# A change to a kernel

A Trainium2 kernel in raw Bass. Each change is traced through the code before it is run; then its result is given, and at the end why.

## The inputs

From the reference program:

~~~python
kernel_name = 'mk_decoder_postln_d2_seqx_r8_3a3897'
~~~

The reference program's inputs, by name, type and shape:

~~~text
x: float32 [32, 128, 128]
ctx_1024: float32 [32, 77, 128]
mask_Bx1x1xS2_if1: int32 [32, 1, 1, 77]
L0_attn_w_q: float32 [16, 64, 128]
L0_attn_w_k: float32 [16, 64, 128]
L0_attn_w_v: float32 [16, 64, 128]
L0_attn_w_o: float32 [128, 1024]
L0_xattn_Wq: float32 [128, 128]
L0_xattn_bq: float32 [128]
L0_xattn_Wk: float32 [128, 128]
L0_xattn_bk: float32 [128]
L0_xattn_Wv: float32 [128, 128]
L0_xattn_bv: float32 [128]
L0_xattn_Wo: float32 [128, 128]
L0_xattn_bo: float32 [128]
L0_xattn_w1: float32 [64, 3]
L0_xattn_b1: float32 [64]
L0_xattn_w2: float32 [64, 64]
L0_xattn_b2: float32 [64]
L0_xattn_w3: float32 [1, 64]
L0_xattn_b3: float32 [1]
L0_ffn_router_w: float32 [8, 128]
L0_ffn_expert_weights: float32 [8, 128, 128]
L1_attn_in_proj_w: float32 [512, 128]
L1_attn_conv_w: float32 [256, 1, 4]
L1_attn_conv_b: float32 [256]
L1_attn_x_proj_w: float32 [96, 256]
L1_attn_dt_proj_w: float32 [256, 64]
L1_attn_dt_proj_b: float32 [256]
L1_attn_A_log: float32 [256, 16]
L1_attn_D: float32 [256]
L1_attn_out_proj_w: float32 [128, 256]
L1_xattn_Wv: float32 [8, 8]
L1_xattn_Wk: float32 [8, 8]
L1_xattn_Wq: float32 [8, 8]
L1_xattn_Wo: float32 [128, 128]
L1_xattn_bo: float32 [128]
L1_ffn_gate_w: float32 [8, 128]
L1_ffn_w1: float32 [8, 128, 128]
L1_ffn_b1: float32 [8, 128]
L1_ffn_w2: float32 [8, 128, 128]
L1_ffn_b2: float32 [8, 128]
L1_ffn_w3: float32 [8, 128, 128]
L1_ffn_b3: float32 [8, 128]
L1_ffn_sw1: float32 [256, 128]
L1_ffn_sw2: float32 [256, 128]
L1_ffn_sw3: float32 [128, 256]
~~~

## The kernel

This version passes the check below. Parts that the changes do not touch are left out, as marked.

~~~python
from contextlib import ExitStack
import concourse.bass as bass
from concourse import mybir
F32 = mybir.dt.float32
BF16 = mybir.dt.bfloat16
I32 = mybir.dt.int32
ALU = mybir.AluOpType
ACT = mybir.ActivationFunctionType
X = mybir.AxisListType.X
P = 128
B = 32
G = 4
NG = B // G
W = G * P
SC = 77
# ... lines 16 to 18 left out
E = 8
DI, NS, DR, KC = 256, 16, 64, 4
LOG_T_MIN, LOG_T_MAX = -2.302585092994046, 2.302585092994046
def stage_memory(nc, memory):
    return lambda name, shape, dtype=F32: memory.enter_context(nc.sbuf_tensor(name, shape, dtype))
class Core:
    pass
# ... lines 26 to 34 stand in the diff
        dve.bn_stats(c.bn[:, j, :], c.resid[:, j, :])
    dve.drain()
    for j in range(G):
# ... lines 38 to 40 left out
def tail_dve_norm(c, dve, n):
    dve.wait_ge(c.rstd_done, n + 1)
    dve.wait_ge(c.y_stored, (n + 1) * 16)
    if not c.last:
        dve.wait_ge(c.y_transposed, n + 1)
    for j in range(G):
        last = dve.tensor_scalar(c.ys[:, j, :], c.resid[:, j, :], c.meanvar[:, j, 0:1], c.rstd[:, j:j + 1],
                                 ALU.subtract, ALU.mult)
    last.then_inc(c.y_normed, 1)
# ... lines 50 to 55 left out
def tail_pe(c, pe, n, bank):
    if c.last:
        return
    pe.wait_ge(c.y_normed, n + 1)
    for j in range(G):
        last = pe.transpose(bank[:, j * P:(j + 1) * P], c.ys[:, j, :], c.w["ident"][:, :])
    last.then_inc(c.y_transposed, 1)
def tail_act(c, act, n, bank):
# ... lines 64 to 125 stand in the diff
    S = 2 * G
    VARIANCE, RSTD, NORM, TAIL = 1, 2, 2, 4
    sem, bank = c.sem, c.bank
    memory = ExitStack()
    sb = stage_memory(nc, memory)
# ... lines 131 to 161 left out
    with nc.Block() as block:
# ... lines 163 to 166 left out
        def _(pool):
            def normalise(g, s, half):
                q = 2 * s + half
                pool.wait_ge(sum_inverted, g * (2 * S) + (q + 1))
                pool.tensor_tensor(probs[:, q % 4, :, :], probs[:, q % 4, :, :],
                                   row_inv[:, q % 4, :].unsqueeze(2).broadcast_to([P, 4, P]),
                                   ALU.mult).then_inc(normed, 1)
# ... lines 174 to 182 left out
        def _(pe):
            def project(g, j, ch):
                t = g * (G * CH) + (j * CH + ch)
                if ch == 0 and j % G == 0:
                    pe.wait_ge(c.xTs_loaded, (g + n0 + j // G + 1) * 16)
# ... lines 188 to 199 left out
            def scores(g, s):
# ... lines 201 to 205 left out
                for half in range(2):
                    mask = pe.matmul(out[half][:, :], c.ident16[:, :], c.causal16[:, :], start=True, stop=False)
                if s == 2 * (G - 1):
                    mask.then_inc(c.xTs_used, 1)
                for m in range(4):
                    for half in range(2):
                        rows, hp = slice(64 * half, 64 * half + 64), 4 * (s % 2) + m
# ... lines 213 to 225 left out
            def times_v(g, s):
# ... lines 227 to 231 left out
                for m in range(4):
                    for half in range(2):
                        rows, h = slice(64 * half, 64 * half + 64), 8 * (s % 2) + 2 * m + half
# ... lines 235 to 272 left out
            def first():
# ... lines 274 to 277 left out
        def _(act):
# ... lines 279 to 333 left out
            def first():
# ... lines 335 to 339 left out
        def _(dve):
# ... lines 341 to 350 left out
            def invert_sum(g, s, half):
# ... lines 352 to 355 left out
                dve.reciprocal(row_inv[:, q % 4, :], row_sum[:, half, :]).then_inc(sum_inverted, 1)
# ... lines 357 to 371 left out
def cross_attention(c, nc, stage):
    n0 = c.n0
    tempered = stage == 1
    w = {k[3:]: v for k, v in c.w.items() if k.startswith("x0_" if tempered else "x1_")}
    NC = 4
    HC = XH // NC
    QF = HC * XD
# ... lines 379 to 383 left out
    sem, bank = c.sem, c.bank
    memory = ExitStack()
    sb = stage_memory(nc, memory)
    pre = f"s{stage}_"
# ... lines 388 to 396 left out
    score_banks = c.psum[:, 0:4, 0:HC * SC].rearrange("p q (m t) -> p q m t", m=HC)
# ... lines 398 to 406 left out
    if tempered:
# ... lines 408 to 422 left out
        inv_t_ready, scaled = sem(pre + "inv_t_ready"), sem(pre + "scaled")
        v_bias = w["bv"]
    else:
        SCALE = float(P) ** -0.5
        mask_int = sb(pre + "mask_int", [P, B * SC], I32)
        key_bias = sb(pre + "key_bias", [P, B, SC], BF16)
# ... lines 429 to 434 stand in the diff
    def entries_of(k):
        if k < 0:
            return FRONT
        out = []
        for j in range(G):
            turns = there(k, j, TURN)
            out += [f"turn{j}_0", f"turn{j}_1", f"turn{j}_2"] if turns else []
            side = [x for x in SIDE[j] if (1 <= k <= NG if x.startswith("mlp") else k + 1 < NG)]
            out += side[:1] + ([f"turn{j}_3"] if turns else []) + side[1:]
        return out
    class Body:
        def __init__(self, k, g, base):
            self.k, self.g, self.base, self.order = k, g, base, entries_of(k)
            self.former = entries_of(k - 1)
        def number(self, name):
            return self.base + self.order.index(name)
        def slot(self, name):
            return (len(self.before()) + self.order.index(name)) % 2
        def before(self):
            return sum((entries_of(k) for k in range(-1, self.k)), [])
        def number_before(self, name):
            return self.base + (self.former.index(name) - len(self.former))
        def at(self, j, lag=0):
            return self.g * G + (j - lag)
        def sides(self, j):
            return [x for x in SIDE[j] if x in self.order]
        def tail(self, j, when):
            return self.g - when[0] + n0 if j == when[1] and 0 <= self.k - when[0] < NG else None
    def run(fori, first, body):
        first()
        base = len(FRONT)
        for k in range(3):
            body(Body(k, k, base))
            base += len(entries_of(k))
        step = len(entries_of(3))
        with fori(0, 2) as r:
            for i in range(2):
                body(Body(3 + i, r * 2 + (3 + i), base + r * (2 * step) + i * step))
        base += 4 * step
        for k in range(7, LAST + 1):
            body(Body(k, k, base))
            base += len(entries_of(k))
# ... lines 477 to 530 stand in the diff
        @block.gpsimd
        def _(pool):
            def spread_keys(i, slot, j):
                pool.wait_ge(scores_done, i + 2)
                pool.tensor_tensor(keys[:, j, :, :], k_sb[:, slot, j, :].unsqueeze(1).broadcast_to([P, HC, SC]),
                                   own_head, ALU.mult).then_inc(keys_done, 1)
# ... lines 537 to 543 left out
            def scale(at, j):
                i, slot, own = at.at(j, EXP), (at.k + (j - EXP) // G) % 2, (j - EXP) % G
                pool.wait_ge(pv_done, i + 5)
                pool.tensor_tensor(probs[:, own, :, :], raw[:, slot * G + own, :, :],
                                   inv_t[:, own, :].unsqueeze(2).broadcast_to([P, XH, SC]),
                                   ALU.mult).then_inc(scaled, 1)
            def normalise(i, j):
                pool.wait_ge(sum_inverted, i + 1)
                inverse = row_inv[:, j, :].unsqueeze(2).broadcast_to([P, XH, SC])
                pool.tensor_tensor(probs[:, j, :, :], probs[:, j, :, :], inverse, ALU.mult).then_inc(normed, 1)
            def statistics(g, slot):
                pool.wait_ge(sums_inverted, g + 1)
                pool.wait_ge(inv_t_ready, g + 1)
                pool.tensor_tensor(square[:, :, :], sum2[:, slot * G:(slot + 1) * G, :], inv1[:, :, :], ALU.mult)
                pool.tensor_tensor(qk_heads[:, :, :], qk_sum[:, :].unsqueeze(2).broadcast_to([P, G, XH]),
                                   c.w["head_of"][:, :].unsqueeze(1).broadcast_to([P, G, XH]), ALU.mult)
# ... lines 560 to 567 stand in the diff
                for j in range(2):
                    spread_keys(j, 0, j)
            def body(at):
                for j in range(G):
                    if tempered and there(at.k, j, EXP):
                        if (j - EXP) % G == 0:
                            pool.wait_ge(inv_t_ready, at.g + ((j - EXP) // G + 2))
                        scale(at, j)
                    if tempered and j == 0 and 1 <= at.k <= NG:
                        statistics(at.g - 1, (at.k - 1) % 2)
                    if there(at.k, j, -2):
                        if j == 2:
                            pool.wait_ge(ring_free, at.number("k") + 3)
                        spread_keys(at.at(j, -2), (at.k + (j + 2) // G) % 2, (j + 2) % G)
                    if there(at.k, j, VALUES):
                        if j == VALUES:
                            pool.wait_ge(ring_free, at.number_before("v") + 3)
                        spread_values(at.at(j, VALUES), (at.k + (j - VALUES) // G) % 2, (j - VALUES) % G)
                    if (n := at.tail(j, BIASED)) is not None:
                        add_bias(n)
                    if there(at.k, j, EXP):
                        normalise(at.at(j, EXP), (j - EXP) % G)
                    if (n := at.tail(j, RESIDUAL)) is not None:
                        tail_pool(c, pool, n)
# ... lines 592 to 598 left out
        def _(pe):
            def entry(number):
                pe.wait_ge(ring_free, number + 1)
            def scores(at, j):
                i = at.at(j)
                if j == 0:
# ... lines 605 to 611 stand in the diff
                queries = (qT if tempered else xT2)[:, at.k % 2, columns]
                if not tempered:
                    bias = key_bias[:, bass.ds(i, 1), :].broadcast_to([P, HC, SC])
                    for q in range(NC):
                        pe.matmul(score_banks[:, q, :, :], c.ident16[:, :], bias, start=True, stop=False)
                for q in range(NC):
                    rows = slice(q * QF, (q + 1) * QF)
                    last = pe.matmul(score_banks[:, q, :, :], queries[rows, :], keys[rows, j, :, :],
                                     start=tempered, stop=True)
                last.then_inc(scores_done, 1)
            def project(g, name, number, slot):
# ... lines 623 to 637 stand in the diff
                    pe.matmul(out[:, 0:G * SC], w["wk"][:, :] if tempered else w_qk[:, :], c.ctxTs[:, :],
                              start=True, stop=True).then_inc(ring_done, 1)
            def temperature_layer(at, layer):
# ... lines 641 to 650 left out
                else:
                    pe.wait_ge(ring_free, at.number(f"mlp{layer - 1}") + 3)
                    rows, weight, source = ((64, w["w1"], feats), (P, w["w2"], hidden1), (P, w["w3"], hidden2))[layer - 1]
# ... lines 654 to 665 left out
            def times_v(at, j):
# ... lines 667 to 671 left out
                if j == (TAIL[1] + 1) % G and at.k >= min(turned, 3):
                    pe.wait_ge(c.yT_copied, at.g + (n0 + 2 - turned))
# ... lines 674 to 678 left out
            def project_out(at, j):
                i, own = at.at(j, TURN + 1), (j - TURN - 1) % G
                pe.wait_ge(outT_copied, i + 2)
                if own == 0:
                    pe.wait_ge(c.resid_done, at.g + ((j - TURN - 1) // G + n0 + 1))
                pe.matmul(c.y_bank[:, own * P:(own + 1) * P], heads_outT[:, (j - TURN - 1) % 2, :], w["wo"][:, :],
                          start=True, stop=True).then_inc(out_done, 1)
            def first():
                for i, name in enumerate(FRONT):
                    project(0, name, i, i % 2)
            def body(at):
                def side(name):
                    if name.startswith("mlp"):
                        temperature_layer(at, int(name[3:]))
                    else:
                        project(at.g + 1, name, at.number(name), at.slot(name))
                for j in range(G):
                    turns, values = there(at.k, j, TURN), there(at.k, j, TURN + 1)
                    if there(at.k, j):
                        scores(at, j)
                    if turns:
                        turn(at, j, 0)
                        turn(at, j, 1)
                    if values:
                        times_v(at, j)
                    if turns:
                        turn(at, j, 2)
                    for name in at.sides(j)[:1]:
                        side(name)
                    if turns:
                        turn(at, j, 3)
                    for name in at.sides(j)[1:]:
                        side(name)
                    if values:
                        project_out(at, j)
                    if (n := at.tail(j, TAIL)) is not None and not c.last:
                        pe.wait_ge(outT_copied, at.at(j, TURN + 1) + 2 if values else B + 1)
                        if not values:
                            pe.wait_ge(c.yT_copied, n + 1)
                        tail_pe(c, pe, n, pv_bank)
            pe.wait_ge(zeros_set, 1)
            if not tempered:
                pe.matmul(pv_bank[:, 0:P], w["wk"][:, :], w["wq"][:, :], start=True, stop=True).then_inc(w_qk_done, 1)
# ... lines 722 to 725 left out
        def _(act):
# ... lines 727 to 733 left out
            def exp(at, j):
                i, own = at.at(j, EXP), (j - EXP) % G
                if tempered:
                    act.wait_ge(scaled, i + 9)
# ... lines 738 to 758 left out
            def temperature_layer(at, layer):
                src = ring_bank[at.slot(f"mlp{layer}")]
                act.wait_ge(ring_done, at.number(f"mlp{layer}") + 1)
                out, rows, func, bias = ((feats, 3, ACT.Identity, w["feat_bias"]), (hidden1, 64, ACT.Gelu, w["b1"]),
                                         (hidden2, 64, ACT.Gelu, w["b2"]), (log_t, P, ACT.Identity, w["b3"]))[layer]
                act.activation(out[:, :], src[0:rows, 0:G * XH], func, bias=bias[:, 0:1]).then_inc(ring_free, 1)
            def inverse_temperature(g):
                act.wait_ge(clipped, g + 1)
                act.wait_ge(scaled, g * G + 8)
                act.activation(inv_t[:, :, :].rearrange("p j h -> p (j h)"), clip_t[:, :], ACT.Exp, scale=-1.0)\
                    .then_inc(inv_t_ready, 1)
            def copy_turn(at, j, k):
# ... lines 771 to 774 left out
                act.activation(probsT[0:SC, (j - TURN) % 2, k * HC:(k + 1) * HC, :], src, ACT.Copy).then_inc(ring_free, 1)
            def copy_outT(at, j):
# ... lines 777 to 779 left out
                act.activation(heads_outT[:, (j - TURN - 1) % 2, :], pv_bank[:, 0:P], ACT.Copy).then_inc(outT_copied, 1)
            def first():
                for i, name in enumerate(FRONT):
                    take(0, 0, name, i, i % 2)
            def body(at):
                def side(name):
                    if name.startswith("mlp"):
                        temperature_layer(at, int(name[3:]))
                    else:
                        take(at.g + 1, (at.k + 1) % 2, name, at.number(name), at.slot(name))
                for j in range(G):
                    turns, values = there(at.k, j, TURN), there(at.k, j, TURN + 1)
                    if turns:
                        copy_turn(at, j, 0)
                        copy_turn(at, j, 1)
                    if there(at.k, j, EXP):
                        exp(at, j)
                    if values:
                        copy_outT(at, j)
                    if turns:
                        copy_turn(at, j, 2)
                    for name in at.sides(j)[:1]:
                        side(name)
                    if turns:
                        copy_turn(at, j, 3)
                    for name in at.sides(j)[1:]:
                        side(name)
                    if tempered and there(at.k, j):
                        first_exp(at, j)
                    if tempered and j == 1 and 1 <= at.k <= NG:
                        inverse_temperature(at.g - 1)
                    if (n := at.tail(j, TAIL)) is not None:
                        tail_act(c, act, n, pv_bank)
# ... lines 813 to 816 left out
            if not tempered:
                act.wait_ge(w_qk_done, 1)
                act.activation(w_qk[:, :], pv_bank[:, 0:P], ACT.Copy).then_inc(w_qk_copied, 1)
            run(act.Fori, first, body)
        @block.vector
        def _(dve):
            def shift(at, j):
                i, slot = at.at(j), at.k % 2 * G + j
                dve.wait_ge(scores_done, i + 6)
                if tempered:
                    dve.wait_ge(scaled, i + 1)
                elif there(at.k, j, G):
# ... lines 829 to 837 stand in the diff
                                  largest.unsqueeze(3).broadcast_to([P, NC, HC, SC]), ALU.subtract)\
                    .then_inc(shift_done, 1)
            def sums(at, j):
                dve.wait_ge(exp1_done, at.at(j) * 2 + 2)
                dve.tensor_reduce(sum1[:, j, :], exp1[:, j % 2, 0, :, :], X, ALU.add)
                dve.tensor_reduce(sum2[:, at.k % 2 * G + j, :], exp1[:, j % 2, 1, :, :], X, ALU.add).then_inc(sums_done, 1)
            def averages(at):
                dve.wait_ge(ring_free, at.number_before("q") + 3)
                dve.tensor_reduce(qsum[:, :], qT[:, at.k % 2, :].rearrange("p (j t) -> p j t", j=G), X, ALU.add)
                dve.tensor_reduce(ksum[:, :], k_sb[:, at.k % 2, :, :], X, ALU.add).then_inc(averaged, 1)
# ... lines 848 to 856 left out
            def invert_sum(at, j):
                i, own = at.at(j, EXP), (j - EXP) % G
                dve.wait_ge(probs_done, i + 1)
                dve.tensor_reduce(row_sum[:, own, :], probs[:, own, :, :], X, ALU.add)
                dve.drain()
                dve.reciprocal(row_inv[:, own, :], row_sum[:, own, :]).then_inc(sum_inverted, 1)
            def residual(n):
# ... lines 864 to 870 stand in the diff
                for j in range(G):
                    dve.bn_stats(c.bn[:, j, :], c.resid[:, j, :])
# ... lines 873 to 877 left out
            def body(at):
                for j in range(G):
                    if (n := at.tail(j, RESIDUAL)) is not None:
                        residual(n)
                    if not tempered and there(at.k, j, EXP):
                        invert_sum(at, j)
                    if there(at.k, j):
                        shift(at, j)
                    if tempered and j == 0 and there(at.k, j):
                        averages(at)
                    if tempered and there(at.k, j, EXP):
                        invert_sum(at, j)
                    if tempered and there(at.k, j):
                        sums(at, j)
                    if tempered and j == G - 1 and there(at.k, j):
                        invert_sums(at)
                    if tempered and j == 1 and 1 <= at.k <= NG:
                        clip(at)
                    if (n := at.tail(j, RESIDUAL)) is not None:
                        variance(n)
                    if (n := at.tail(j, NORM)) is not None:
                        tail_dve_norm(c, dve, n)
# ... lines 900 to 902 left out
            else:
                dve.wait_ge(mask_loaded, 16)
                dve.tensor_scalar(key_bias[:, :, :].rearrange("p b t -> p (b t)"), mask_int[:, :], 0, -1e20,
                                  ALU.is_equal, ALU.mult).then_inc(mask_ready, 1)
            run(dve.Fori, lambda: None, body)
    memory.close()
def route(c, nc, pre, weight, wT, finish):
    memory = ExitStack()
    sb = stage_memory(nc, memory)
    sem = lambda name: c.sem(pre + name)
# ... lines 913 to 921 left out
    with nc.Block() as block:
# ... lines 923 to 940 left out
        def _(act):
            act.wait_ge(shift_done, 1)
            act.activation(probs[:, :, :], shifted[:, :, :], ACT.Exp).then_inc(exp_done, 1)
            for g in range(NG):
                act.wait_ge(turned, g + 1)
                act.activation(wT[:, g * W:(g + 1) * W], c.bank(1 + g % 2)[:, :], ACT.Copy).then_inc(copied, 1)
# ... lines 947 to 989 left out
def linear_experts(c, nc, stage):
    n0 = c.n0
    sem, bank = c.sem, c.bank
    memory = ExitStack()
    sb = stage_memory(nc, memory)
    R = 4
    wT = sb("e_wT", [P, B * P], BF16)
    bias = sb("e_bias", [P, B])
    scaled = sb("e_scaled", [P, R, W])
    w_done, scaled_done, used = sem("e_w_done"), sem("e_scaled_done"), sem("e_used")
    bias_added = sem("e_bias_added")
    w_bank = [bank(1), bank(2)]
# ... lines 1002 to 1019 left out
    with nc.Block() as block:
# ... lines 1021 to 1030 left out
        def _(pe):
            def group(g, tail):
                for s in range(E + 2):
                    if s < E:
                        pe.wait_ge(scaled_done, g * E + (s + 1))
                        broadcast_weight(c, pe, w_bank[s % 2], wT, g, s).then_inc(w_done, 1)
                    if s == 2:
                        pe.wait_ge(c.resid_done, g + n0 + 1)
                        pe.matmul(c.y_bank[:, :], c.ident16[:, :], c.zeros16[:, :], start=True, stop=False)
                    if s >= 2:
                        e = s - 2
                        pe.wait_ge(scaled_done, g * E + (e + 3))
                        for j in range(G):
# ... lines 1044 to 1051 stand in the diff
            def turn(g):
                if not c.last:
                    pe.wait_ge(c.yT_copied, g + n0 + 1)
                tail_pe(c, pe, g + n0, bank(3))
            run(pe.Fori, group, turn)
        @block.scalar
        def _(act):
            def group(g, tail):
                if tail is not None:
                    tail_act(c, act, tail + n0, bank(3))
            run(act.Fori, group, lambda g: tail_act(c, act, g + n0, bank(3)))
        @block.vector
        def _(dve):
# ... lines 1065 to 1077 stand in the diff
                dve.wait_ge(used, g * E + (E + R))
                dve.wait_ge(bias_added, g + 1)
                tail_dve_variance(c, dve, g + n0)
# ... lines 1081 to 1098 left out
def gated_experts(c, nc, stage):
    n0 = c.n0
    sem, bank = c.sem, c.bank
    memory = ExitStack()
    sb = stage_memory(nc, memory)
    NSH = 2
    NI = NSH + E
    wT = sb("f_wT", [P, B * P], BF16)
    scaled = sb("f_scaled", [P, 2, W])
# ... lines 1108 to 1117 left out
    w_bank, h_bank, gate_bank = [bank(1), bank(2)], [bank(3), bank(6)], [bank(4), bank(0)]
# ... lines 1119 to 1122 left out
    def run(fori, group, after):
        group(0, None)
        with fori(0, NG - 1) as r:
            group(r + 1, r)
        after(NG - 1)
# ... lines 1128 to 1134 stand in the diff
                pool.wait_ge(product_done, g * NI + (NSH + e + 3))
                if e == 0:
                    pool.wait_ge(y_done, g + 1)
                    former = no_sum[:, :]
                else:
                    pool.wait_ge(added, g * E + (e + 2))
# ... lines 1141 to 1152 left out
        def _(pe):
            def weight(g, s):
                e = s - NSH
                pe.wait_ge(masked, g * E + (e + 1))
                broadcast_weight(c, pe, w_bank[e % 2], wT, g, e).then_inc(w_done, 1)
# ... lines 1158 to 1164 stand in the diff
                    pe.wait_ge(scaled_done, g * E + (e + 1))
                pe.wait_ge(hidden_done, n + 1)
                pe.matmul(h_bank[s % 2][:, :], w_h, rhs, start=True, stop=True).then_inc(h_done, 1)
                pe.wait_ge(product_done, n + 1)
                pe.matmul(gate_bank[s % 2][:, :], w_gate, rhs, start=True, stop=True).then_inc(gate_done, 1)
# ... lines 1170 to 1175 left out
            def accumulate_shared(g, s):
                pe.wait_ge(product_done, g * NI + (s + 3))
                if s == 0:
                    pe.wait_ge(c.resid_done, g + n0 + 1)
# ... lines 1180 to 1184 left out
            def accumulate_experts(g):
                pe.wait_ge(added, g * E + (E + 2))
                for j in range(G):
                    last = pe.matmul(c.y_bank[:, j * P:(j + 1) * P],
                                     expert_sum[:, (E - 1) % 2, j * P:(j + 1) * P], c.w["ident"][:, :],
# ... lines 1190 to 1196 stand in the diff
                    if s == 0 and tail is not None:
                        accumulate_experts(tail)
                    if NSH <= s + 1 < NI:
                        weight(g, s + 1)
                    if NSH <= s - 1 < NI:
# ... lines 1202 to 1209 stand in the diff
            def group(g, tail):
                for s in range(NI):
                    n = g * NI + s
# ... lines 1213 to 1224 left out
        @block.vector
        def _(dve):
            def scale(g, s):
# ... lines 1228 to 1234 stand in the diff
                dve.wait_ge(gate_copied, g * E + (e + 1))
                dve.scalar_tensor_tensor(gate[:, s % 2, :], w_bank[e % 2][:, :], 0.0, gate[:, s % 2, :],
                                         ALU.is_ge, ALU.mult).then_inc(masked, 1)
            def multiply(g, s):
                n = g * NI + s
                if s < NSH:
                    dve.wait_ge(hidden_done, n + 3)
                    dve.wait_ge(gate_done, n + 3)
                    dve.wait_ge(added, g * E + (s + 1))
                    dve.tensor_tensor(product[:, s % 2, :], gate_bank[s % 2][:, :], hidden[:, s % 2, :],
                                      ALU.mult).then_inc(product_done, 1)
                    return
                e = s - NSH
                dve.wait_ge(masked, g * E + (e + 3))
                dve.wait_ge(out_done, g * E + (e + 1))
                if e < 2:
                    dve.wait_ge(shared_summed, g * NSH + (e + 1))
                else:
                    dve.wait_ge(added, g * E + (e + 1))
                dve.scalar_tensor_tensor(product[:, s % 2, :], out_bank[:, :], c.w["f_b2"][:, e:e + 1],
                                         gate[:, s % 2, :], ALU.add, ALU.mult).then_inc(product_done, 1)
# ... lines 1256 to 1276 left out
def mamba(c, nc, stage):
    n0 = c.n0
    sem, bank = c.sem, c.bank
    memory = ExitStack()
    sb = stage_memory(nc, memory)
    TD = DI // P
    U = NS * TD
    R, RD, RR, RC = 4, 8, 8, 4
# ... lines 1285 to 1321 left out
    def run(fori, front, group, tail):
# ... lines 1323 to 1325 left out
            group(r + 1, r + 2, r)
        group(NG - 1, None, NG - 2)
        tail(NG - 1)
# ... lines 1329 to 1335 stand in the diff
                pool.wait_ge(lost_done, h + 1)
                pool.tensor_tensor(positive[:, :, :], positive[:, :, :], lost[:, :, :], ALU.subtract)\
                    .then_inc(linear_done, 1)
            def group(g, h, tail):
                for m in range(U):
# ... lines 1341 to 1344 left out
                    pool.tensor_tensor(read[:, m % RR, :], state[:, m % R, :], c_wide[:, n % RC, :], ALU.mult).then_inc(read_done, 1)
# ... lines 1346 to 1354 left out
        def _(pe):
            def entry(h, name, products):
                pe.wait_ge(ring_free, number(h, name) + 1)
# ... lines 1358 to 1374 stand in the diff
                if n == 8:
                    entry(h, "bc", [(3 * BC, c.w["m_x_proj"][:, t, DR:DR + 3 * BC], u[:, t, :]) for t in range(TD)])
                if n == 9:
# ... lines 1378 to 1390 left out
            def sum_state(g, m):
                n, t = m // TD, m % TD
                pe.wait_ge(read_done, g * U + (m + 1 + 2 * R))
                pe.matmul(sum_bank[t][:, :], c.w["ident"][:, :], read[:, m % RR, :],
                          start=False, stop=(n == NS - 1)).then_inc(summed, 1)
            def project_out(g):
                pe.wait_ge(y_ready, g * TD + 4)
                pe.wait_ge(c.resid_done, g + n0 + 1)
                if not c.last:
                    pe.wait_ge(c.yT_copied, g + n0 + 1)
# ... lines 1401 to 1442 left out
        def _(act):
# ... lines 1444 to 1446 left out
            def front_step(h, n):
                if n == 3:
                    for t in range(TD):
# ... lines 1450 to 1452 left out
                        act.activation(padded[:, t, :, KC - 1:], by_sequence(src[:, :]), ACT.Copy).then_inc(ring_free, 1)
                if n == 8:
# ... lines 1455 to 1458 left out
                    for t in range(TD):
                        act.wait_ge(gate_done, h + 1)
                        act.activation(z[:, t, :], taken(h, f"z{t}")[:, :], ACT.Copy).then_inc(ring_free, 1)
                if n == 11:
                    act.activation(dt_in[0:DR, :], taken(h, "dt")[0:DR, :], ACT.Copy).then_inc(ring_free, 1)
# ... lines 1464 to 1521 left out
        def _(dve):
            def tap(h, k, t):
                if k == 1:
                    dve.wait_ge(ring_free, number(h, f"in{t}") + 3)
                first = KC - 1 - k
# ... lines 1527 to 1563 left out
            def scan_unit(g, m):
# ... lines 1565 to 1567 left out
                dve.tensor_tensor_scan(state[:, m % R, :], decay[:, m % RD, :], drive_bank[m % 2][:, :], 0.0,
                                       ALU.mult, ALU.add).then_inc(scanned, 1)
            def gated_output(g):
                for t in range(TD):
# ... lines 1572 to 1575 left out
                    dve.tensor_tensor(y[:, t, :], sum_bank[t][:, :], gate[:, t, :], ALU.mult).then_inc(y_ready, 1)
# ... lines 1577 to 1637 left out
def decoder(nc, dram, out, stages=(0, 1, 2, 3, 4, 5)):
    c = Core()
    c.x_dram = dram["x"].rearrange("b p d -> p b d")
    c.xT_dram = dram["xT"]
    c.dram = dram
    c.out_dram = out.rearrange("b p d -> p b d")
    c.sem = nc.alloc_semaphore
    c.sb = lambda name, shape, dtype=F32: nc.alloc_sbuf_tensor(name, shape, dtype)
    psum = nc.alloc_psum_tensor("psum", [P, 8, 512], F32)
    c.psum = psum
    c.bank = lambda i: psum[:, i, :]
    c.y_bank = c.bank(7)
# ... lines 1650 to 1655 left out
    c.x_all = c.sb("x_all", [P, B, P])
    c.xT_all = c.sb("xT_all", [P, B * P])
    c.xs = c.sb("xs", [P, G, P])
# ... lines 1659 to 1665 stand in the diff
    c.var_eps = c.sb("var_eps", [P, G])
    c.rstd = c.sb("rstd", [P, G])
    c.w |= {name: early_memory.enter_context(nc.sbuf_tensor("w_" + name, *WEIGHTS[name])) for name in EARLY}
    c.early_loaded, c.late_loaded = c.sem("early_loaded"), c.sem("late_loaded")
    c.late = late
# ... lines 1671 to 1683 stand in the diff
            sp.wait_ge(c.early_loaded, 16 * len(KEPT + EARLY))
            if stages[0] != 0:
# ... lines 1686 to 1698 left out
        c.last = stage == stages[-1]
        c.n0 = stages.index(stage) * NG
# ... lines 1701 to 1768 left out
def kernel(**inputs):
# ... lines 1770 to 1774 left out
    dram = {name: nc.dram_tensor("in_" + name, v.shape, mybir.dt.from_np(v.dtype), kind="ExternalInput").ap()
# ... lines 1776 to 1780 left out
~~~

## The check

Each version is built for the chip and then run in the instruction-level simulator with its race detector on. The run must end, and the outputs must be finite and agree with the reference within bounds. A version can fail by a data race, a semaphore race, a deadlock, NaN or inf, wrong values, a read of memory that it has not written, or a refusal by the build. The simulator fills memory that was never written with NaN and refuses most reads of bytes that still belong to an earlier tile.

## Change 1, to the kernel above

~~~diff
--- before.py
+++ after.py
@@ -26,9 +26,14 @@
 def ones_credit(engine, pairs):
     for semaphore, count in pairs:
         engine.sem_inc(semaphore, count)
+def rows_of(c, g):
+    return c.xs[:, :, :] if c.n0 == 0 else c.x_all[:, bass.ds(g * G, G), :]
+def columns_of(c, g):
+    return c.xT_all[:, bass.ds(g * W, W)]
 def tail_dve_variance(c, dve, n):
-    dve.wait_ge(c.xs_loaded, (n + 1) * 16)
-    dve.tensor_tensor(c.resid[:, :, :], c.y_bank[:, :].rearrange("p (j d) -> p j d", j=G), c.xs[:, :, :],
+    if c.n0 == 0:
+        dve.wait_ge(c.xs_loaded, (n + 1) * 16)
+    dve.tensor_tensor(c.resid[:, :, :], c.y_bank[:, :].rearrange("p (j d) -> p j d", j=G), rows_of(c, n - c.n0),
                       ALU.add).then_inc(c.resid_done, 1)
     dve.drain()
     for j in range(G):
@@ -64,62 +69,33 @@
     if c.last:
         return
     act.wait_ge(c.y_transposed, n + 2)
-    act.wait_ge(c.yT_stored, (n + 1) * 16)
-    act.activation(c.yTs[:, :], bank[:, :], ACT.Copy).then_inc(c.yT_copied, 1)
-def load_xT(c, sp, n, g, source_T, with_ctx=False):
-    sp.wait_ge(c.xTs_used, n + 1)
-    sp.dma_start(c.xTs[:, :], source_T[:, bass.ds(g * W, W)]).then_inc(c.xTs_loaded, 16)
-    if with_ctx:
-        sp.dma_start(c.ctxTs[:, :], c.dram["ctxT"][:, bass.ds(g * (G * SC), G * SC)]).then_inc(c.ctx_loaded, 16)
-def load_xs(c, sp, n, g, source):
-    sp.wait_ge(c.resid_done, n + 1)
-    sp.dma_start(c.xs[:, :, :], source[:, bass.ds(g * G, G), :]).then_inc(c.xs_loaded, 16)
-def store_x(c, sp, n, g, target, target_T):
-    sp.wait_ge(c.y_normed, n + 1)
+    act.activation(columns_of(c, n - c.n0), bank[:, :], ACT.Copy).then_inc(c.yT_copied, 1)
+def load_x(c, sp, g):
+    sp.wait_ge(c.xTs_used, g + 1)
+    sp.dma_start(c.xTs[:, :], c.xT_dram[:, bass.ds(g * W, W)]).then_inc(c.xTs_loaded, 16)
+    sp.wait_ge(c.resid_done, g + 1)
+    sp.dma_start(c.xs[:, :, :], c.x_dram[:, bass.ds(g * G, G), :]).then_inc(c.xs_loaded, 16)
+def store_x(c, sp, g):
+    target = c.out_dram if c.last else c.x_all
+    sp.wait_ge(c.y_normed, g + c.n0 + 1)
     sp.dma_start(target[:, bass.ds(g * G, G), :], c.ys[:, :, :]).then_inc(c.y_stored, 16)
-    if target_T is not None:
-        sp.wait_ge(c.yT_copied, n + 2)
-        sp.dma_start(target_T[:, bass.ds(g * W, W)], c.yTs[:, :]).then_inc(c.yT_stored, 16)
-def ends_of(c):
-    source = (c.x_dram, c.xT_dram) if c.n0 == 0 else (c.x_all, c.xT_all)
-    target = (c.out_dram, None) if c.last else (c.x_all, c.xT_all)
-    return source + target
 def all_stored(c, sp):
     sp.wait_ge(c.y_stored, (c.n0 + NG) * 16 + 16)
-    if not c.last:
-        sp.wait_ge(c.yT_stored, (c.n0 + NG) * 16 + 16)
 def load_late(c, sp):
     for name in c.late:
         sp.dma_start(c.w[name][:], c.dram[name]).then_inc(c.late_loaded, 16)
 def sp_stage(c, sp, first=False):
-    n0 = c.n0
-    source, source_T, target, target_T = ends_of(c)
-    load_xT(c, sp, n0, 0, source_T)
-    load_xs(c, sp, n0, 0, source)
     if first:
+        load_x(c, sp, 0)
         load_late(c, sp)
     with sp.Fori(0, NG - 1) as g:
-        load_xT(c, sp, g + n0 + 1, g + 1, source_T)
-        load_xs(c, sp, g + n0 + 1, g + 1, source)
-        store_x(c, sp, g + n0, g, target, target_T)
-    store_x(c, sp, n0 + NG - 1, NG - 1, target, target_T)
+        if first:
+            load_x(c, sp, g + 1)
+        store_x(c, sp, g)
+    store_x(c, sp, NG - 1)
     all_stored(c, sp)
     if first:
         sp.wait_ge(c.late_loaded, 16 * len(c.late))
-def sp_stage_ahead(c, sp, with_ctx):
-    n0 = c.n0
-    source, source_T, target, target_T = ends_of(c)
-    load_xT(c, sp, n0, 0, source_T, with_ctx)
-    load_xT(c, sp, n0 + 1, 1, source_T, with_ctx)
-    load_xs(c, sp, n0, 0, source)
-    with sp.Fori(0, NG - 2) as g:
-        load_xT(c, sp, g + n0 + 2, g + 2, source_T, with_ctx)
-        load_xs(c, sp, g + n0 + 1, g + 1, source)
-        store_x(c, sp, g + n0, g, target, target_T)
-    load_xs(c, sp, n0 + NG - 1, NG - 1, source)
-    store_x(c, sp, n0 + NG - 2, NG - 2, target, target_T)
-    store_x(c, sp, n0 + NG - 1, NG - 1, target, target_T)
-    all_stored(c, sp)
 def causal_attention(c, nc, stage):
     n0 = c.n0
     CH = 6
@@ -429,6 +405,7 @@
         xT2 = sb(pre + "xT2", [P, 2, W])
         w_qk = sb(pre + "w_qk", [P, P])
         v_bias = sb(pre + "v_bias", [P, P])
+        queries_loaded = sem(pre + "queries_loaded")
         mask_loaded, w_qk_done, w_qk_copied = sem(pre + "mask_loaded"), sem(pre + "w_qk_done"), sem(pre + "w_qk_copied")
     def there(k, j, lag=0):
         return 0 <= k * G + j - lag < B
@@ -477,54 +454,35 @@
     with nc.Block() as block:
         @block.sync
         def _(sp):
-            source, source_T, target, target_T = ends_of(c)
             def number_of_v(g):
                 return sum(len(entries_of(k)) for k in range(-1, g - 1)) + entries_of(g - 1).index("v")
-            def load_x(g):
-                if tempered:
-                    sp.wait_ge(c.xTs_used, g + n0 + 1)
-                elif g > 1:
+            def load_queries(g):
+                if g > 1:
                     sp.wait_ge(scores_done, (g - 2) * G + (G + 5))
-                sp.dma_start(c.xTs[:, :] if tempered else xT2[:, g % 2, :], source_T[:, bass.ds(g * W, W)]).then_inc(c.xTs_loaded, 16)
+                sp.dma_start(xT2[:, g % 2, :], columns_of(c, g)).then_inc(queries_loaded, 16)
             def load_ctx(g):
                 if g > 0:
                     sp.wait_ge(ring_free, number_of_v(g - 1) + 3)
                 sp.dma_start(c.ctxTs[:, :], c.dram["ctxT"][:, bass.ds(g * (G * SC), G * SC)]).then_inc(c.ctx_loaded, 16)
-            def store_rows(g):
-                sp.wait_ge(c.y_normed, g + n0 + 1)
-                sp.dma_start(target[:, bass.ds(g * G, G), :], c.ys[:, :, :]).then_inc(c.y_stored, 16)
-            def store_columns(g):
-                sp.wait_ge(c.yT_copied, g + n0 + 2)
-                sp.dma_start(target_T[:, bass.ds(g * W, W)], c.yTs[:, :]).then_inc(c.yT_stored, 16)
-            if not tempered:
-                sp.dma_start(mask_int[:, :], c.dram["mask"]).then_inc(mask_loaded, 16)
-            load_x(0)
-            load_ctx(0)
-            load_xs(c, sp, n0, 0, source)
             if tempered:
-                for g in range(1, 5):
-                    load_x(g)
+                for g in range(5):
                     load_ctx(g)
                 for g in range(NG):
-                    if g + 1 < NG:
-                        load_xs(c, sp, g + n0 + 1, g + 1, source)
-                    store_rows(g)
+                    store_x(c, sp, g)
                     if g + 5 < NG:
-                        load_x(g + 5)
                         load_ctx(g + 5)
-                    store_columns(g)
             else:
-                load_x(1)
+                sp.dma_start(mask_int[:, :], c.dram["mask"]).then_inc(mask_loaded, 16)
+                load_ctx(0)
+                load_queries(0)
+                load_queries(1)
                 for g in (1, 2, 3):
                     load_ctx(g)
-                load_x(2)
+                load_queries(2)
                 for g in range(NG):
-                    if g + 1 < NG:
-                        load_xs(c, sp, g + n0 + 1, g + 1, source)
-                    store_rows(g)
-                    store_columns(g)
+                    store_x(c, sp, g)
                     if g + 3 < NG:
-                        load_x(g + 3)
+                        load_queries(g + 3)
                     if g + 4 < NG:
                         load_ctx(g + 4)
             all_stored(c, sp)
@@ -560,8 +518,8 @@
                 pool.drain()
                 pool.tensor_tensor(square[:, :, :], square[:, :, :], inv1[:, :, :], ALU.mult).then_inc(feats_ready, 1)
             def add_bias(n):
-                pool.wait_ge(c.xs_loaded, (n + 1) * 16)
-                pool.tensor_tensor(c.xs[:, :, :], c.xs[:, :, :], w["bo"][:, :].unsqueeze(1).broadcast_to([P, G, P]),
+                rows = rows_of(c, n - n0)
+                pool.tensor_tensor(rows, rows, w["bo"][:, :].unsqueeze(1).broadcast_to([P, G, P]),
                                    ALU.add).then_inc(xs_biased, 1)
             def first():
                 pool.wait_ge(ring_free, FRONT.index("k") + 3)
@@ -605,7 +563,7 @@
                     if tempered:
                         pe.wait_ge(ring_free, at.number_before("q") + 3)
                     else:
-                        pe.wait_ge(c.xTs_loaded, (at.g + n0 + 1) * 16)
+                        pe.wait_ge(queries_loaded, (at.g + 1) * 16)
                 pe.wait_ge(keys_done, i + 6)
                 pe.wait_ge(shift_done, i + 1)
                 columns = slice(j * P, (j + 1) * P)
@@ -623,15 +581,12 @@
                 entry(number)
                 out = ring_bank[slot]
                 if name == "q":
-                    pe.wait_ge(c.xTs_loaded, (g + n0 + 1) * 16)
-                    last = pe.matmul(out[:, :], w["wq"][:, :], c.xTs[:, :], start=True, stop=True)
+                    last = pe.matmul(out[:, :], w["wq"][:, :], columns_of(c, g), start=True, stop=True)
                     last.then_inc(ring_done, 1)
                 elif name == "v":
                     for j in range(G):
                         last = pe.matmul(out[0:SC, j * P:(j + 1) * P], c.ctxTs[:, j * SC:(j + 1) * SC],
                                          w["wv"][:, :], start=True, stop=True)
-                        if tempered and j == 0:
-                            last.then_inc(c.xTs_used, 1)
                     last.then_inc(ring_done, 1)
                 else:
                     pe.wait_ge(c.ctx_loaded, (g + c.ctx0 + 1) * 16)
@@ -829,9 +784,7 @@
                     turned = at.number(f"turn{j - 1}_3") if j else at.number_before(f"turn{G - 1}_3")
                     dve.wait_ge(ring_done, turned + 1)
                 largest = row_max[:, slot, :].rearrange("p (q m) -> p q m", q=NC)
-                reduced = dve.tensor_reduce(largest, score_banks, X, ALU.max)
-                if not tempered and j == G - 1:
-                    reduced.then_inc(c.xTs_used, 1)
+                dve.tensor_reduce(largest, score_banks, X, ALU.max)
                 dve.drain()
                 out = raw[:, slot, :, :] if tempered else probs[:, j, :, :]
                 dve.tensor_tensor(out.rearrange("p (q m) t -> p q m t", q=NC), score_banks,
@@ -864,7 +817,7 @@
                 dve.drain()
                 dve.wait_ge(out_done, (n - n0) * G + (G + 2))
                 dve.wait_ge(xs_biased, n - n0 + 1)
-                dve.tensor_tensor(c.resid[:, :, :], c.y_bank[:, :].rearrange("p (j d) -> p j d", j=G), c.xs[:, :, :],
+                dve.tensor_tensor(c.resid[:, :, :], c.y_bank[:, :].rearrange("p (j d) -> p j d", j=G), rows_of(c, n - n0),
                                   ALU.add).then_inc(c.resid_done, 1)
             def variance(n):
                 dve.drain()
@@ -1044,8 +997,6 @@
                             last = pe.matmul(c.y_bank[:, j * P:(j + 1) * P], scaled[:, e % R, j * P:(j + 1) * P],
                                              c.w["e_experts"][:, e, :], start=False,
                                              stop=(e == E - 1 and j == G - 1))
-                            if e == E - 1 and j == 0:
-                                last.then_inc(c.xTs_used, 1)
                         last.then_inc(used, 1)
                     if s == 7 and tail is not None:
                         turn(tail)
@@ -1065,13 +1016,11 @@
             def scale(g, e):
                 dve.wait_ge(w_done, g * E + (e + 1))
                 dve.wait_ge(used, g * E + (e + 1))
-                if e == 0:
-                    dve.wait_ge(c.xTs_loaded, (g + n0 + 1) * 16)
-                dve.tensor_tensor(scaled[:, e % R, :], w_bank[e % 2][:, :], c.xTs[:, :], ALU.mult)\
+                dve.tensor_tensor(scaled[:, e % R, :], w_bank[e % 2][:, :], columns_of(c, g), ALU.mult)\
                     .then_inc(scaled_done, 1)
             def add_bias(g):
-                dve.wait_ge(c.xs_loaded, (g + n0 + 1) * 16)
-                dve.tensor_tensor(c.xs[:, :, :], c.xs[:, :, :],
+                rows = rows_of(c, g)
+                dve.tensor_tensor(rows, rows,
                                   bias[:, bass.ds(g * G, G)].unsqueeze(2).broadcast_to([P, G, P]), ALU.add)\
                     .then_inc(bias_added, 1)
             def variance(g):
@@ -1128,7 +1077,7 @@
     with nc.Block() as block:
         @block.sync
         def _(sp):
-            sp_stage_ahead(c, sp, with_ctx=False)
+            sp_stage(c, sp)
         @block.gpsimd
         def _(pool):
             def add(g, e):
@@ -1158,7 +1107,7 @@
             def inner(g, s):
                 n = g * NI + s
                 if s < NSH:
-                    rhs, w_h, w_gate = c.xTs[:, :], c.w["f_sw1"][:, s, :], c.w["f_sw2"][:, s, :]
+                    rhs, w_h, w_gate = columns_of(c, g), c.w["f_sw1"][:, s, :], c.w["f_sw2"][:, s, :]
                 else:
                     e = s - NSH
                     rhs, w_h, w_gate = scaled[:, e % 2, :], c.w["f_w1"][:, e, :], c.w["f_w3"][:, e, :]
@@ -1190,7 +1139,6 @@
                                      start=False, stop=(j == G - 1))
                 last.then_inc(y_done, 1)
             def group(g, tail):
-                pe.wait_ge(c.xTs_loaded, (g + n0 + 1) * 16)
                 for s in range(NI + 1):
                     if s < NI:
                         inner(g, s)
@@ -1202,8 +1150,6 @@
                         outer(g, s - 1)
                     if 2 <= s < NSH + 2:
                         accumulate_shared(g, s - 2)
-                    if s == NI - 1:
-                        pe.sem_inc(c.xTs_used, 1)
             run(pe.Fori, group, accumulate_experts)
         @block.scalar
         def _(act):
@@ -1228,7 +1174,7 @@
                 e = s - NSH
                 dve.wait_ge(w_done, g * E + (e + 1))
                 dve.wait_ge(gate_done, g * NI + (s + 1))
-                dve.scalar_tensor_tensor(scaled[:, e % 2, :], w_bank[e % 2][:, :], 0.0, c.xTs[:, :],
+                dve.scalar_tensor_tensor(scaled[:, e % 2, :], w_bank[e % 2][:, :], 0.0, columns_of(c, g),
                                          ALU.max, ALU.mult).then_inc(scaled_done, 1)
             def mask(g, s):
                 e = s - NSH
@@ -1329,7 +1275,7 @@
     with nc.Block() as block:
         @block.sync
         def _(sp):
-            sp_stage_ahead(c, sp, with_ctx=False)
+            sp_stage(c, sp)
         @block.gpsimd
         def _(pool):
             def add_linear(h):
@@ -1358,17 +1304,14 @@
                 out = ring_bank[ENTRIES.index(name) % 2]
                 for i, (rows, weights, operand) in enumerate(products):
                     last = pe.matmul(out[0:rows, :], weights, operand, start=(i == 0), stop=(i == len(products) - 1))
-                    if name == "dt" and i == 0:
-                        last.then_inc(c.xTs_used, 1)
                 last.then_inc(ring_done, 1)
             def front_step(h, n):
                 if n == 0:
-                    pe.wait_ge(c.xTs_loaded, (h + n0 + 1) * 16)
                     for t in range(TD):
-                        entry(h, f"in{t}", [(P, c.w["m_in"][:, t * P:(t + 1) * P], c.xTs[:, :])])
+                        entry(h, f"in{t}", [(P, c.w["m_in"][:, t * P:(t + 1) * P], columns_of(c, h))])
                 for t in range(TD):
                     if n == 4 + t:
-                        entry(h, f"z{t}", [(P, c.w["m_in"][:, (TD + t) * P:(TD + t + 1) * P], c.xTs[:, :])])
+                        entry(h, f"z{t}", [(P, c.w["m_in"][:, (TD + t) * P:(TD + t + 1) * P], columns_of(c, h))])
                 if n == 7:
                     pe.wait_ge(u_done, h * TD + TD)
                     entry(h, "dt", [(DR, c.w["m_x_proj"][:, t, 0:DR], u[:, t, :]) for t in range(TD)])
@@ -1659,7 +1602,6 @@
     c.xTs = c.sb("xTs", [P, W])
     c.ctxTs = c.sb("ctxTs", [P, G * SC])
     c.ys = c.sb("ys", [P, G, P])
-    c.yTs = c.sb("yTs", [P, W])
     c.resid = c.sb("resid", [P, G, P])
     c.bn = c.sb("bn", [P, G, 6])
     c.meanvar = c.sb("meanvar", [P, G, 2])
@@ -1671,13 +1613,13 @@
     c.resid_done = c.sem("resid_done")
     c.var_done, c.rstd_done = c.sem("var_done"), c.sem("rstd_done")
     c.y_normed, c.y_transposed = c.sem("y_normed"), c.sem("y_transposed")
-    c.y_stored, c.yT_copied, c.yT_stored = c.sem("y_stored"), c.sem("yT_copied"), c.sem("yT_stored")
+    c.y_stored, c.yT_copied = c.sem("y_stored"), c.sem("yT_copied")
     c.xs_loaded, c.xTs_loaded, c.xTs_used = c.sem("xs_loaded"), c.sem("xTs_loaded"), c.sem("xTs_used")
     c.ctx_loaded = c.sem("ctx_loaded")
     with nc.Block() as block:
         @block.sync
         def _(sp):
-            ones_credit(sp, [(c.resid_done, 1), (c.y_stored, 16), (c.yT_stored, 16), (c.y_transposed, 1),
+            ones_credit(sp, [(c.resid_done, 1), (c.y_stored, 16), (c.y_transposed, 1),
                              (c.yT_copied, 1), (c.xTs_used, 1)])
             for name in KEPT + EARLY:
                 sp.dma_start(c.w[name][:], dram[name]).then_inc(c.early_loaded, 16)
~~~

### Trace

1. The hunks, in order.
 - Helpers: `rows_of` gives `c.xs` at n0 == 0, else `x_all[:, g*G..]`. `columns_of` gives `xT_all[:, g*W..]`. `tail_dve_variance` reads `rows_of` and waits on `xs_loaded` only at n0 == 0.
 - `tail_act` writes `columns_of` directly; the `yT_stored` wait goes.
 - `load_x`, `store_x`, `sp_stage` are rewritten; `sp_stage_ahead` and `ends_of` go.
 - Cross attention: new semaphore `queries_loaded`; SP program rewritten; `add_bias` works in place on `rows_of`; the PE wait for queries is renamed; "q" reads `columns_of`; both `xTs_used` increments go; `residual` reads `rows_of`.
 - Linear experts: `xTs_used` goes; `scale` and `add_bias` use the resident tensors.
 - Gated and mamba: `sp_stage`; shared `rhs`, `scale` and "in"/"z" read `columns_of`; waits and increments go.
 - Setup: `yTs` and `yT_stored` go.

2. Space and names. `x_all` and `xT_all` are already SBUF allocations of 32*128*4 = 16 KiB per partition each. `yTs` (2 KiB) leaves, so SBUF shrinks. One semaphore leaves and one arrives. The linear sync block is left out; `sp_stage(c, sp)` keeps a compatible signature.

3. Operand legality. `columns_of` is fp32 [128, 512], like `c.xTs`. It is a PE moving operand of 512 columns, a DVE input and an ACT output in SBUF, all starting at partition 0. `rows_of` is [128, 4, 128] fp32, and Pool touches it only in SBUF. Run-time offsets already occur in `key_bias[:, bass.ds(i, 1), :]` on PE and `bias[:, bass.ds(g * G, G)]` on DVE. The largest index is 7: 7*512+512 = 4096, the tensor's width.

4. Stage 0 loads. `load_x(c, sp, 0)` waits `xTs_used` >= 1 (credit 1) and `resid_done` >= 1 (credit 1). Trip g=0 waits `xTs_used` >= 2, given by the `mask` increment at s == 6 of group 0, and `resid_done` >= 2, given by group 0's residual, then stores group 0. Trip 6 waits 8 and 8. This is the former order with n0 = 0. No later stage waits on `xs_loaded`, `xTs_loaded` or `xTs_used` in the printed lines, so their missing later increments strand nobody.

5. Stores. `store_x(g)` waits `y_normed` >= g+n0+1 and DMAs `ys` to `x_all`. Norm n waits `y_stored` >= (n+1)*16 with credit 16, so norm 1 of stage 0 needs 32, meaning store 0. Norm n also waits `y_transposed` >= n+1, so PE has finished reading the old `ys`. At the end `all_stored` waits (n0+8)*16+16, the credit plus all stores.

6. Can the store overwrite rows still needed? In a later stage `x_all` group g is read by the residual on DVE. The store of g follows `y_normed` for g, whose `tensor_scalar` ops come after `rstd_done`, which follows group g's residual on the same chain. Other groups occupy disjoint rows. Closed by `sp.wait_ge(c.y_normed, g + c.n0 + 1)`.

7. Bias in place. Cross attention: Pool writes rows n then increments `xs_biased`; DVE waits `xs_biased` >= n-n0+1 before the add. Losing the `xs_loaded` wait lets Pool run ahead, but each group has its own rows, so there is no slot to protect. Linear: DVE increments `bias_added`, and `dve.wait_ge(bias_added, g + 1)` precedes `tail_dve_variance`. Each group is biased once per stage, then replaced by the store.

8. Can ACT overwrite columns g before their last reader in the same stage?
 - Tempered: the reader is PE's "q" matmul for g. The write waits `y_transposed` >= n+2, raised by a transpose of group g far later on PE. The Trainium skill's TensorE page says matmuls complete in program order.
 - Second cross stage: the reader is the DMA into `xT2`. PE waits `queries_loaded` before scores of g, and the tail of g depends on those scores.
 - Linear: `scale(g, e)` on DVE feeds PE through `scaled_done`, then `y_bank`, residual, norm, transpose.
 - Gated: shared matmuls and `scale` precede the group's sum by the same chain.
 - Mamba: "in" and "z" of h precede h's output; the front runs at most two groups ahead, on columns the tail of r does not touch.
 All but gated, the last stage, where ACT writes no columns, are closed by `act.wait_ge(c.y_transposed, n + 2)`.

9. Queries ring. `load_queries(0)` and `(1)` fill slots 0 and 1. `load_queries(2)` waits `scores_done` >= 9. DVE's `shift` for entry i waits i+6, so scores i=3 gives 9: group 0 is finished. `load_queries(7)` waits 5*4+9 = 29, entry 23, the end of group 5. PE waits (g+1)*16, from 16 to 128, on a fresh semaphore: 8 loads give 128.

10. Loads 0 and 1 are both in flight on `queries_loaded`. Could PE's wait for 16 be met by mixed partial increments? The DMA page warns of exactly this on silicon. The removed code issued `load_x(0)` and `load_x(1)` on `xTs_loaded`, with no wait on load 0's completion between them, both from `xT_all` and the same size. The same engine, shape and threshold spacing passed. What changed is that `load_ctx(0)` and the row load no longer lie between the two. A small risk remains.

11. SP deadlock, tempered. SP issues `load_ctx(0..4)` first; `load_ctx(4)` waits until v of group 3 has been taken, which PE projects in body k=2. Could that need store 0? Only this stage's norm 1, n = 9, needs `y_stored` 160, and SP made the same five context loads before its first store in the old program. The new program drops waits between them and adds none. After `store_x(g)`, `load_ctx(g + 5)` keeps its place. The second cross stage keeps its order of stores, queries and contexts, minus the wait on `yT_copied`. Gated and mamba now have SP only store, which cannot stall on loads.

12. Did removed waits protect something else? `xTs_loaded` on PE and DVE throttled only the load buffer. Gated `inner` is still held by `hidden_done`, `product_done` and `scaled_done`; mamba by `ring_free`; linear `scaled` by `used`. The transpose bank is held by `yT_copied` at the printed reuses (`pe.wait_ge(c.yT_copied, ...)`), independent of `yT_stored`.

13. Stage boundary. Formerly SP waited for the column DMA; now ACT writes group 7's columns last, and the next stage's PE reads columns 0 without a wait. What orders column 7, or any column, against the next block? Columns 0 to 6 have the same producer and lie earlier in ACT's queue. The boundary is the end of `nc.Block()`, whose body is not printed. The passing code already depends on it for engine writes: `route`'s last `wT` copy on ACT counts only its local `copied`, and `broadcast_weight` reads `wT` in a following block; `memory.close()` also hands SBUF to the next stage on it. A boundary that finishes engine work covers the new write. For the rows, `all_stored` on SP still precedes it.

14. Build-time values. `c.n0` is a Python integer fixed per stage while instructions are made. `n - c.n0` on a loop expression matches the existing `(n - n0) * G`. In stage 0, `rows_of` returns `c.xs`, with its `xs_loaded` wait retained.

15. Weighing. No printed count or ordering breaks. The riskiest new access is ACT writing `xT_all` in place while the same stage still reads it, closed by `y_transposed` >= n+2 behind each group's own consumers; next are the block boundary and the two queries loads sharing a semaphore, both resting on mechanisms already in use. The forecast is a pass.

Verdict before the run: it passes the check (chance of passing: 85 in 100).

### Result

The version failed with a semaphore race.

~~~text
SemaphoreRace: PE (I-10115) waits for semaphore $203 s4_queries_loaded >= 16, which can be met by SP (I-9798) (incremented it to 16) and also by SP (I-9799) (incremented it to 32): on hardware the wait may pass after either.
~~~

## Trying a fix

Step 10 found it: PE's wait for 16 on `s4_queries_loaded` can be met while load 0 (to 16) and load 1 (to 32) are both in flight. Each load needs its predecessor's full count first.

~~~diff
--- before.py
+++ after.py
@@ -460,4 +460,6 @@
                 if g > 1:
                     sp.wait_ge(scores_done, (g - 2) * G + (G + 5))
+                if g > 0:
+                    sp.wait_ge(queries_loaded, g * 16)
                 sp.dma_start(xT2[:, g % 2, :], columns_of(c, g)).then_inc(queries_loaded, 16)
             def load_ctx(g):
~~~

Before load g, SP waits for g * 16, which is exactly the g loads already issued. Every increment beyond a PE threshold of (g + 1) * 16 is therefore ordered after those that PE counts. The awaited loads need nothing from later SP instructions, so no deadlock arises, and no space or semaphore is added. The remaining risk is a second fault hidden behind this one, perhaps in the in-place writes of the resident tensors or at left-out lines. Chance of passing: 86 in 100.

The patched version passed the check.

The pass confirms that the added wait in `load_queries` removes the report; the version was not run on a chip. The patch cures the fault and keeps the whole change, but gives up the overlap of query loads 0 and 1. Load 2 was already ordered: SP issues it after `load_ctx(3)`, whose wait needs v of group 2, and PE projects that only after its wait for 32. "Each load needs its predecessor's full count first" does not hold with a semaphore per `xT2` slot: loads 0 and 1 could then stay in flight together. The printed code shows no other place to mend.

## Why change 1 failed

A wait for at least a count proves a certain load complete only if every increment that it does not count is ordered after the wait, or after the increments that it counts. This follows from how the check treats such waits. The Trainium skill's DMA page gives the mechanism: a DMA adds its 16 in parts from up to 16 engines, so a chip could pass the wait with slot 0 stale. Before the change, too, SP did not wait for load 0 between the two loads.

The trace in hindsight. Step 10 found the pair and the DMA-page warning, then set them aside because the removed code "passed". The `resid_done` wait in `load_xs`, between the old loads, was already met and did not wait for load 0. Two other DMAs lay between, which may explain why that run was not reported; no message shows it. A pass there was no proof of order.

Step 9's count "8 loads give 128" is right, but it does not show that each threshold identifies one load: the printed waits of `load_queries(g)` ask for the scores of g-2 at most, and load 1 has no wait at all. Step 8's second bullet rested on the same wait, which for group 0 did not by itself prove that load 0 had finished reading `xT_all`; the patched version makes it do so. The guard `if g > 1:` and the single `queries_loaded` showed this before the run.

Step 11 is false where it says that the second cross stage keeps its order of queries and contexts: `load_ctx(0)` moved from between the first two query loads to before them, as step 10 partly noted. Step 15's "No printed count or ordering breaks" does not hold for the `queries_loaded` wait. Steps 13 and 15 leaned on unprinted or inherited mechanisms, though the patched version passes with the block boundary of step 13 unchanged.

To carry over. When a change moves or renames DMA loads into a ring, check for each wait whether a load on the same semaphore that it does not count is ordered neither after the wait nor after the loads that it counts. If so, use one semaphore per slot, or issue that load only after the counted loads have completed or the wait has passed, and do not take an earlier pass as proof of order.
